# A change to a kernel

A Trainium2 kernel in raw Bass. Each change is traced through the code before it is run; then its result is given, and at the end why.

## The inputs

From the reference program:

~~~python
kernel_name = 'mk_cond_resid_d4_seqx_r4_e3e60c'
~~~

The reference program's inputs, by name, type and shape:

~~~text
x: float32 [8, 256, 1024]
itok_B_0_4: int32 [8]
condB_codebook: float32 [8]
itok_B_0_2: int32 [8]
itok_B_0_7: int32 [8]
L0_cond_weight: float32 [1024, 1024]
L0_cond_lora_A: float32 [5, 1024, 32]
L0_cond_lora_B_w: float32 [1024, 32]
L1_cond_weight: float32 [1024, 1024]
L1_cond_scale_log: float32 [1024, 8, 1]
L1_cond_lora_A: float32 [64, 1024]
L1_cond_lora_B: float32 [1024, 64]
L2_cond_W: float32 [1024, 1024]
L2_cond_lora_A: float32 [5, 1024, 32]
L2_cond_lora_B_w: float32 [1024, 32]
L3_cond_W: float32 [1024, 1024]
L3_cond_Wr: float32 [8, 1024]
L3_cond_A: float32 [8, 16, 1024]
L3_cond_B: float32 [8, 1024, 16]
~~~

## The kernel

This version passes the check below. Parts that the changes do not touch are left out, as marked.

~~~python
from contextlib import ExitStack
from math import factorial
import concourse.bass as bass
from concourse import mybir
ALU = mybir.AluOpType
ACT = mybir.ActivationFunctionType
AX = mybir.AxisListType
F32 = mybir.dt.float32
F32R = mybir.dt.float32r
I32 = mybir.dt.int32
U32 = mybir.dt.uint32
P = 128
# ... lines 13 to 26 left out
def build(nc, x, lab0, codebook, lab2, lab7, W0, A0, B0, W1, scale_log, A1, B1, W2, A2, B2, W3, Wr, A3, B3, out):
# ... lines 28 to 32 left out
    KT = D // P
# ... lines 34 to 46 left out
    NEST = (6, 5, 4, 3)
# ... lines 48 to 95 left out
    with ExitStack() as ctx:
# ... lines 97 to 569 left out
        def _(act):
# ... lines 571 to 581 left out
                if k < 4:
                    act.copy(hg_hi[:, k, 0:HD], w3_at(k)[:, 0:HD]).then_inc(half_hi, 1)
                    act.copy(hg_hi[:, k, HD:D], w3_at(k)[:, HD:D]).then_inc(split_hi, 1)
                else:
                    act.copy(hg_hi[:, k, 0:D], w3_at(k)).then_inc(split_hi, 1)
                if k == 1:
                    act.wait_ge(w_in[0], 16)
                    act.copy(w_hi[:, 0, 2:KT], w_st[:, 0, 2:KT]).then_inc(w_hi_done, 1)
                if k in (3, 4):
                    act.wait_ge(a3_t, k - 2)
                    for bank in ((0, 1), (2,))[k - 3]:
                        k0, k1 = a3_tiles[bank]
                        act.copy(hg_hi[:, k0:k1, C_H:C_LOGIT], a3_at(bank, k0, k1)[:, :, 0:ER]).then_inc(a3_hd, 1)
                if k == 3:
                    act.wait_ge(wr_t, 1)
                    act.copy(hg_hi[:, :, C_LOGIT:C_LOW2], wr_tr[:, :, 0:E]).then_inc(wr_hd, 1)
                if k == 6:
                    act.wait_ge(a1_in, 16)
                    act.copy(a_hi[0:R1], a1_st[0:R1]).then_inc(a1_hd, 1)
            w2_high(1)
            act.wait_ge(a1_hd, 1)
            act.copy(a_hi[R1:2 * R1], a_hi[0:R1].bitcast(F32)).then_inc(a1_hd, 1)
            act.wait_ge(b1_t, 1)
            act.mul(bst[0:R1], aux[0:R1, :], 0.5).then_inc(b1_hd, 1)
            act.wait_ge(small_in, 64)
            act.mul(bs[:, :, 0:R], b2_raw, 0.5).then_inc(b2_hd, 1)
            def copy_delta(n):
                act.wait_ge(ld_done, n + 1)
                if n >= 2:
                    act.wait_ge(w1e_done, n - 1)
                act.copy(ldelta[n % 2][:], aux[:, :]).then_inc(ld_ready, 1)
            def raise_(n, j):
                for h in range(2):
                    ks = slice(h * HALF, (h + 1) * HALF)
                    act.wait_ge(dq_step, 2 * (n * len(NEST) + NEST.index(j)) + h + 1)
                    act.add(q[:, ks], q[:, ks], steps[:, j - 1:j]).then_inc(dq_added, 1)
            def normalise(n):
                act.wait_ge(v_ready, n + 1)
                act.wait_ge(tables, 1)
                for gr in range(G1):
                    at = a_t[:, n, gr * P:(gr + 1) * P]
                    act.activation(at, at, ACT.Copy, scale=rscale[:, n, gr:gr + 1]).then_inc(n_ready, 1)
            def evacuate(dst, slot, row0, rows, width):
                parts = thirds(width)
                part = parts[0][1]
                banks = acc[row0:row0 + rows, slot, :].rearrange("p (n c) -> p n c", n=3)
                even = 3 if width == 3 * part else 2
                last = act.copy(dst[:, 0:even * part].rearrange("p (n c) -> p n c", n=even), banks[:, 0:even, 0:part])
                if even == 2:
                    last.then_inc(acc_part, 1)
                    last = act.copy(dst[:, 2 * part:width], banks[:, 2, 0:width - 2 * part])
                last.then_inc(acc_free, 1)
            def w2_step(t):
                act.wait_ge(acc_done, pass_of(t - 2) + 1)
                w2_high(t)
            def w1_high(n):
                act.wait_ge(w1_t, 2 * (n + 1))
                act.wait_ge(acc_done, pass_of(KT + n - 2) + 1)
                w_high(n, wt[:])
            def out_g(m):
                p = pass_of(m)
                act.wait_ge(acc_done, p + 1)
                evacuate(g[:, m, :], p % 2, 0, P, C_LOW2)
            def out_a(n):
                p = pass_of(KT + n)
                act.wait_ge(acc_done, p + 1)
                evacuate(a_t[:, n, :], p % 2, 0, P, C_A)
            def w0_high(k):
                act.wait_ge(w0_eye, k + 1)
                wait_used(act, KT, k)
                act.copy(hg_hi[:, k, 0:C_A], w0_raw[:, k, 0:C_A]).then_inc(split_hi, 1)
            out_g(0)
            w2_step(2)
            copy_delta(0)
            normalise(0)
            raise_(0, 6)
            copy_delta(1)
            raise_(0, 5)
            w2_step(3)
            raise_(0, 4)
# ... lines 662 to 714 stand in the diff
            raise_(6, 4)
            w1_high(2)
            out_a(0)
            raise_(6, 3)
            normalise(7)
            raise_(7, 6)
            raise_(7, 5)
            w1_high(3)
            out_a(1)
            raise_(7, 4)
            raise_(7, 3)
            w1_high(4)
            out_a(2)
            w1_high(5)
            out_a(3)
            w1_high(6)
            out_a(4)
            w1_high(7)
            out_a(5)
            out_a(6)
            def c_left_high(name, p):
                at = C_LEFT.index((name, p))
                if at >= 4:
                    before, q_ = C_LEFT[at - 4]
                    act.wait_ge(c_step, nth(C_STEPS, C_LAST_USE[before], q_))
                if name[0] != "A":
                    act.wait_ge(c_sum, nth(C_SUMS, name, p))
                act.copy(quartered(c_left(name, p)[0]), c_raw(name, p)).then_inc(c_hd, 1)
            def next_left_high(at):
                c_left_high(*C_LEFT[at])
            def table_high(kind, k):
                end = 2048 * (k + 1) if kind == "m" else 16384 + 4 * C_W * (k + 1)
                wait_used(act, 2 * KT, min(KT - 1, (end - 1) // (4 * C_LOW2)))
                dst, src_ = {"m": (m_hi[:, k], c_block(("B11", "B21")[k // HALF], k % HALF)),
                             "g": (x_hi[:, k, 0:NR], g[:, k, D:C_LOW2]),
                             "a": (x_hi[:, k, NR:], a2_raw[:, k, :])}[kind]
                act.copy(dst, src_).then_inc(table_hd, 1)
            def c_copy(dst, n, name, p, after, cols=slice(0, HD)):
                act.wait_ge(c_step, nth(C_STEPS, after, p))
                act.copy(dst, c_bank(n)[:, cols]).then_inc(c_copied, 1)
            def copy_low_rank(name):
                act.wait_ge(c_step, nth(C_STEPS, name))
                c0, c1 = C_V_COLS[name]
                act.copy(bp[0:R, c0:c1], c_bank(C_V[name])[R:2 * R, 0:c1 - c0]).then_inc(c_copied, 1)
            def c_right_high(op, k):
                if op != "B22":
                    act.wait_ge(c_t_sum, nth(C_T_SUMS, op, k))
                else:
                    act.wait_ge(c_t_sum, nth(C_T_SUMS, "T3", k))
                act.copy(c_right_hi(op, k), c_block(op, k)).then_inc(c_right_hd, 1)
            act.wait_ge(acc_done, 2 * KT)
            act.wait_ge(acc_free, 2 + pass_of(KT + HALF - 1) + 1)
            c_left_high("A11", 0)
            act.wait_ge(a2_in, 16 * LABELS)
            for kind, k in C_TABLES[:-1]:
                table_high(kind, k)
            out_a(7)
            act.wait_ge(acc_free, 2 + 2 * KT + 1)
            c_left_high("A12", 0)
            table_high(*C_TABLES[-1])
            c_left_high("A21", 0)
            c_left_high("A22", 0)
            for p in range(HALF):
                c_copy(c12[:, p], C_X[p], "M1", p, "M1")
                next_left_high(4 * p + 4)
                if p == 0:
                    act.wait_ge(table_split, len(C_TABLES))
                    act.mul(ub[:, :, 0:R], a_t[:, :, D:C_A], 0.5).then_inc(u_hd, 1)
                    act.mul(ub[:, FIRST, 2 * R:3 * R], a_t[:, FIRST, D:C_A], -0.5).then_inc(u_hd, 1)
                    act.wait_ge(u_sum, 1)
                    act.mul(ub[:, SECOND, 2 * R:3 * R], a_t[:, SECOND, D:C_A], 0.5).then_inc(u_hd, 1)
                elif p == 1:
                    c_right_high("T2", 0)
                elif p == 2:
                    c_right_high("T2", 1)
                    c_right_high("T2", 2)
                else:
                    c_right_high("T2", 3)
                    for k in range(HALF):
                        c_right_high("T3", k)
# ... lines 795 to 995 left out
        def _(dve):
# ... lines 997 to 1001 left out
            def w2_low(t):
                w_low(t, w_st[:, t % 2], t + 1)
# ... lines 1004 to 1033 left out
            w2_low(1)
# ... lines 1035 to 1075 left out
                link(dve.tensor_tensor(labf[:, 0:nb], labf[:, 0:nb], labf[:, nb:], ALU.add))
                link(dve.tensor_scalar(labf[:, 0:nb], labf[:, 0:nb], 0.0, LABELS - 1.0, ALU.max, ALU.min))
                dve.tensor_copy(labu[:], labf[:, 0:nb]).then_inc(tables, 1)
                dve.wait_ge(made, 3)
                link(dve.tensor_copy(iota_f[:], iota_i[:]))
                link(dve.tensor_copy(lab7f[:], lab7i[:]))
                for b in range(BATCH):
                    last = dve.tensor_scalar(bias7[:, b, :], iota_f[:], lab7f[:, b:b + 1], 5.0, ALU.is_equal, ALU.mult)
                link(last)
            def split_b2():
                dve.wait_ge(b2_hd, 1)
                dve.scalar_tensor_tensor(out=bs[:, :, R:], in0=b2_raw, scalar=0.5, in1=bs[:, :, 0:R].bitcast(F32),
                                         op0=ALU.mult, op1=ALU.subtract).then_inc(b2_done, 1)
            def nest(x, *js):
                for j in js:
                    for h in range(2):
                        ks = slice(h * HALF, (h + 1) * HALF)
                        n = a_t[:, x, 0:D].rearrange("p (k i) -> p k i", k=KT)[:, ks]
                        if j == NEST[0]:
                            dve.wait_ge(n_ready, G1 * x + HALF * (h + 1))
                            if x:
                                dve.wait_ge(w1e_done, x)
                            dve.tensor_scalar(q[:, ks], n, th(j), steps[:, j:j + 1], ALU.is_gt, ALU.mult).then_inc(dq_step, 1)
                            continue
                        dve.wait_ge(dq_added, 2 * (x * len(NEST) + NEST.index(j + 1)) + h + 1)
                        step = dve.scalar_tensor_tensor(out=q[:, ks], in0=n, scalar=th(j), in1=q[:, ks],
                                                        op0=ALU.is_gt, op1=ALU.mult)
                        if j in NEST:
                            step.then_inc(dq_step, 1)
                        else:
                            link(step)
            def plain(x, j):
                n = a_t[:, x, 0:D].rearrange("p (k i) -> p k i", k=KT)
                link(dve.tensor_scalar(qtmp[:], n, th(j), steps[:, j:j + 1], ALU.is_gt, ALU.mult))
                if j:
                    link(dve.tensor_tensor(q[:], q[:], qtmp[:], ALU.add))
                else:
                    link(dve.scalar_tensor_tensor(out=q[:], in0=qtmp[:], scalar=book[:, 0:1], in1=q[:],
                                                  op0=ALU.add, op1=ALU.add))
            def finish_w1(x):
                dve.wait_ge(ld_eye, x + 1)
                at = row(x).rearrange("p (a k q) -> p k a q", a=QUARTERS, q=Q)
                for k in range(KT):
                    last = dve.scalar_tensor_tensor(
                        out=at[:, k], in0=q[:, k].rearrange("p (a q) -> p a q", a=QUARTERS), scalar=scale[:, x, k:k + 1],
                        in1=ldelta[x % 2][:, k * P:(k + 1) * P].rearrange("p (a q) -> p a q", a=QUARTERS),
                        op0=ALU.mult, op1=ALU.add)
                last.then_inc(w1e_done, 1)
            def turn_w1(n):
                dve.wait_ge(w_split, splits(KT + n - 1))
                dve.wait_ge(wq_in, 16 * (n + 1))
                for half in range(2):
                    ks = slice(half * HALF, (half + 1) * HALF)
                    dve.transpose(wt[:].rearrange("p k (c r) -> p c k r", r=Q)[:, :, ks].bitcast(U32),
                                  wq[:].rearrange("p (c k q) -> p c k q", c=QUARTERS, q=Q)[:, :, ks].bitcast(U32)
                                  ).then_inc(w1_t, 1)
            def add_delta(x):
                dve.wait_ge(w1_in[x], 16)
                dve.wait_ge(ld_ready, x + 1)
                dve.tensor_tensor(row(x), row(x), ldelta[x % 2][:], ALU.add).then_inc(v_ready, 1)
            def add_bp(rows, slot, psum_rows, width):
                for bank, (c0, c1) in enumerate(thirds(width)):
                    last = dve.tensor_tensor(bp[rows, c0:c1], acc[psum_rows, slot, bank * BANK:bank * BANK + c1 - c0],
                                             bp[rows, c0:c1], ALU.add)
                    if bank < 2:
                        last.then_inc(bp_part, 1)
                last.then_inc(bp_added, 1)
            def w1_low(n):
                w_low(n, wt[:], KT + n + 1)
            def w0_low(k):
                dve.wait_ge(split_hi, KT + k + 1)
                dve.tensor_tensor(hg_lo[:, k, 0:C_A], w0_raw[:, k, 0:C_A], hg_hi[:, k, 0:C_A].bitcast(F32),
                                  ALU.subtract).then_inc(h_ready, 1)
            w2_low(2)
            split_b2()
            add_delta(0)
            nest(0, 6, 5)
            add_delta(1)
            nest(0, 4, 3, 2)
            plain(0, 1)
# ... lines 1156 to 1210 stand in the diff
            w1_low(2)
            nest(6, 3, 2)
            turn_w1(3)
            plain(6, 1)
            plain(6, 0)
            finish_w1(6)
            nest(7, 6, 5, 4)
            w1_low(3)
            nest(7, 3, 2)
            turn_w1(4)
            plain(7, 1)
            plain(7, 0)
            finish_w1(7)
            w1_low(4)
            turn_w1(5)
            w1_low(5)
            turn_w1(6)
            w1_low(6)
            turn_w1(7)
            w1_low(7)
            def add_or_take(dst, a, b, op, sem_):
                dve.tensor_tensor(dst, a, b, op).then_inc(sem_, 1)
            def c_left_low(at):
                name, p = C_LEFT[at]
                hi, lo = c_left(name, p)
                dve.wait_ge(c_hd, at + 1)
                dve.tensor_tensor(quartered(lo), c_raw(name, p), quartered(hi).bitcast(F32), ALU.subtract).then_inc(c_split, 1)
            def table_low(kind, k):
                dve.wait_ge(table_hd, C_TABLES.index((kind, k)) + 1)
                dst, src_, high = {"m": (m_lo[:, k], c_block(("B11", "B21")[k // HALF], k % HALF), m_hi[:, k]),
                                   "g": (x_lo[:, k, 0:NR], g[:, k, D:C_LOW2], x_hi[:, k, 0:NR]),
                                   "a": (x_lo[:, k, NR:], a2_raw[:, k, :], x_hi[:, k, NR:])}[kind]
                dve.tensor_tensor(dst, src_, high.bitcast(F32), ALU.subtract).then_inc(table_split, 1)
            def c_right_sums(k):
                add_or_take(ct1[:, k], c_block("B12", k), c_block("B11", k), ALU.subtract, c_t_sum)
                dve.wait_ge(c_t_sum, nth(C_T_SUMS, "T1", k))
                add_or_take(ct2[:, k], c_block("B22", k), ct1[:, k], ALU.subtract, c_t_sum)
                add_or_take(c_block("T3", k), c_block("B22", k), c_block("B12", k), ALU.subtract, c_t_sum)
                dve.wait_ge(c_t_sum, nth(C_T_SUMS, "T2", k))
                add_or_take(ct4[:, k], c_block("B21", k), ct2[:, k], ALU.subtract, c_t_sum)
            def c_right_low(op, k):
                dve.wait_ge(c_right_hd, nth(C_RIGHT, op, k))
                dve.tensor_tensor(c_right_lo(op, k), c_block(op, k), c_right_hi(op, k).bitcast(F32),
                                  ALU.subtract).then_inc(c_right_split, 1)
            def low_rank_low(ks, c, scalar, n):
                dve.wait_ge(u_hd, n)
                dve.scalar_tensor_tensor(out=ub[:, ks, c + R:c + 2 * R], in0=a_t[:, ks, D:C_A], scalar=scalar,
                                         in1=ub[:, ks, c:c + R].bitcast(F32), op0=ALU.mult,
                                         op1=ALU.subtract).then_inc(u_done, 1)
            def c_add(name, p, dst, n, step, other):
                dve.wait_ge(c_step, nth(C_STEPS, step, p))
                dve.wait_ge(c_copied, nth(C_COPIED, other, p))
                src_ = {"M1": c12, "U2": c12, "U3": c21}[other][:, p]
                add_or_take(dst[:, p], c_bank(n), src_, ALU.add, c_added)
            def add_low_rank(name):
                dve.wait_ge(c_copied, nth(C_COPIED, name))
                c0, c1 = C_V_COLS[name]
                add_or_take(bp[0:R, c0:c1], c_bank(C_V[name])[0:R, 0:c1 - c0], bp[0:R, c0:c1], ALU.add, c_added)
            def c_finish(name, p):
                if name == "M5":
                    c_add("C22", p, c22, C_Z[p], "M5", "U3")
                else:
                    c_add("C12", p, c12, C_Z[p], "M3", "U2")
            def first_sums(k):
                dve.wait_ge(c_added, nth(C_ADDED, "C12", k))
                add_or_take(t1[:, k], c12[:, k], c11[:, k], ALU.subtract, t_sum)
                dve.wait_ge(t_sum, sum_count("T1", k))
                add_or_take(t2[:, k], operand("B22", k), t1[:, k], ALU.subtract, t_sum)
            def third_sum(k):
                dve.wait_ge(t_sum, sum_count("T1", k))
                add_or_take(operand("T3", k), operand("B22", k), operand("T3", k), ALU.subtract, t3_sum)
            def fourth_sum(k):
                dve.wait_ge(c_copied, nth(C_COPIED, "C21", k))
                dve.wait_ge(t_sum, sum_count("T2", k))
                add_or_take(operand("T4", k), operand("B21", k), operand("T2", k), ALU.subtract, t4_sum)
            def right_low(op, k):
                if op in ("B21", "T2"):
                    dve.wait_ge(t4_sum, k + 1)
                if op == "B22":
                    dve.wait_ge(t3_sum, k + 1)
# ... lines 1291 to 1930 left out
~~~

## The check

Each version is built for the chip and then run in the instruction-level simulator with its race detector on. The run must end, and the outputs must be finite and agree with the reference within bounds. A version can fail by a data race, a semaphore race, a deadlock, NaN or inf, wrong values, a read of memory that it has not written, or a refusal by the build. The simulator fills memory that was never written with NaN and refuses most reads of bytes that still belong to an earlier tile.

## Change 1, to the kernel above

~~~diff
--- before.py
+++ after.py
@@ -662,53 +662,51 @@
             out_g(1)
             raise_(0, 3)
             normalise(1)
+            w2_step(4)
             raise_(1, 6)
+            out_g(2)
             raise_(1, 5)
-            w2_step(4)
             raise_(1, 4)
-            out_g(2)
             raise_(1, 3)
             copy_delta(2)
             normalise(2)
-            raise_(2, 6)
             w2_step(5)
-            raise_(2, 5)
             out_g(3)
-            raise_(2, 4)
-            raise_(2, 3)
+            for j in NEST:
+                raise_(2, j)
             copy_delta(3)
             normalise(3)
             w2_step(6)
-            raise_(3, 6)
             out_g(4)
-            raise_(3, 5)
-            raise_(3, 4)
-            raise_(3, 3)
+            for j in NEST:
+                raise_(3, j)
             copy_delta(4)
             normalise(4)
             w2_step(7)
             out_g(5)
             for j in NEST:
                 raise_(4, j)
+            w1_high(0)
             copy_delta(5)
             out_g(6)
             normalise(5)
-            w1_high(0)
             act.wait_ge(acc_done, B2_PASS + 1)
             evacuate(bp[R:2 * R, :], B2_PASS % 2, 0, R, C_LOW2)
+            for k in range(3):
+                w0_high(k)
             raise_(5, 6)
+            w0_high(3)
+            w0_high(4)
             raise_(5, 5)
+            w0_high(5)
+            raise_(5, 4)
+            w0_high(6)
+            w0_high(7)
             copy_delta(6)
-            raise_(5, 4)
-            w0_high(0)
-            raise_(5, 3)
-            for k in range(1, 5):
-                w0_high(k)
-            normalise(6)
-            for k in range(5, KT):
-                w0_high(k)
             w1_high(1)
             out_g(7)
+            raise_(5, 3)
+            normalise(6)
             raise_(6, 6)
             raise_(6, 5)
             copy_delta(7)
@@ -1156,55 +1154,55 @@
             w2_low(3)
             plain(0, 0)
             finish_w1(0)
-            nest(1, 6, 5, 4, 3, 2)
+            nest(1, 6, 5)
             w2_low(4)
+            nest(1, 4, 3, 2)
             add_delta(2)
             plain(1, 1)
+            w2_low(5)
             plain(1, 0)
             finish_w1(1)
             nest(2, 6, 5, 4, 3, 2)
-            w2_low(5)
             add_delta(3)
+            w2_low(6)
             plain(2, 1)
             plain(2, 0)
             finish_w1(2)
-            nest(3, 6, 5)
-            w2_low(6)
-            nest(3, 4, 3, 2)
+            nest(3, 6, 5, 4, 3, 2)
             add_delta(4)
+            w2_low(7)
             plain(3, 1)
             plain(3, 0)
             finish_w1(3)
-            nest(4, 6, 5)
-            w2_low(7)
-            nest(4, 4, 3, 2)
+            nest(4, 6, 5, 4)
             turn_w1(0)
+            nest(4, 3, 2)
             add_delta(5)
+            w1_low(0)
             plain(4, 1)
-            plain(4, 0)
-            finish_w1(4)
-            w1_low(0)
             turn_w1(1)
-            nest(5, 6, 5)
             dve.wait_ge(acc_free, 2 + B2_PASS + 1)
             dve.wait_ge(acc_part, B2_PASS + 1)
             add_bp(slice(R, 2 * R), B2_PASS % 2, slice(R, 2 * R), C_LOW2)
-            add_delta(6)
+            plain(4, 0)
+            w0_low(0)
+            finish_w1(4)
+            w0_low(1)
+            w0_low(2)
+            nest(5, 6)
+            w0_low(3)
+            w0_low(4)
+            nest(5, 5)
+            w0_low(5)
             nest(5, 4)
-            w0_low(0)
-            nest(5, 3)
-            w0_low(1)
-            nest(5, 2)
-            w0_low(2)
-            w0_low(3)
-            plain(5, 1)
-            w0_low(4)
-            w0_low(5)
-            plain(5, 0)
             w0_low(6)
             w0_low(7)
+            add_delta(6)
+            nest(5, 3, 2)
+            w1_low(1)
+            plain(5, 1)
+            plain(5, 0)
             finish_w1(5)
-            w1_low(1)
             turn_w1(2)
             nest(6, 6, 5, 4)
             add_delta(7)
~~~

### Trace

1. The diff, hunk by hunk.
   - ScalarE, rows 1 to 3: `w2_step(4)` goes ahead of `raise_(1, 6)`, `out_g(2)` after it, and `w2_step(5)`/`out_g(3)` ahead of all `raise_(2, j)`. `w2_step(6)`/`out_g(4)` stay ahead of `raise_(3, j)`. Touched, among others: `w_hi`, `g`, `acc`, `acc_done`, `acc_free`, `dq_step`.
   - ScalarE, rows 4 to 6: `w1_high(0)` goes ahead of `copy_delta(5)`, and all `w0_high` blocks ahead of `copy_delta(6)`. `raise_(5, 3)` and `normalise(6)` go behind `out_g(7)`. Touched, among others: `hg_hi`, `ldelta`, `split_hi`.
   - VectorE: among others, `w2_low(4..7)`, `turn_w1(0)`, `w1_low(0)`, `turn_w1(1)`, `add_bp`, `plain(4, 0)`, `finish_w1(4)`, `w0_low(k)`, `w1_low(1)` and `add_delta(6)` change place. No buffer, shape, operand or semaphore is new.

2. Are counted semaphores still met in the order their waits assume? Evacuations run `out_g(0)` to `out_g(6)`, then `B2_PASS`, `out_g(7)`, `out_a(0)`, as before the change. The final `acc_free` wait, `2 + 2 * KT + 1`, means 17 passes. With `B2_PASS` at 7 and `pass_of(7)` at 8, `acc_free >= 10` still names the B2 evacuation. `acc_part >= 8` counts seven `out_g` and B2. `w2_low` runs 1 to 7 and then `w1_low(0)`, `(1)`; `w0_high` and `w0_low` run 0 to 7. `copy_delta`, `add_delta` and `finish_w1` each keep ascending rows. Every count keeps its meaning.

3. Row 1. ScalarE: `normalise(1)`, `w2_step(4)` (`acc_done >= 3`), `raise_(1,6)`, `out_g(2)`, `raise_(1,5)`. VectorE: `finish_w1(0)`, `nest(1,6,5)`, `w2_low(4)`, `nest(1,4,3,2)`, `add_delta(2)`. Pass 2 needs `out_g(0)` and the split of block 2; both precede. `nest(1,5)` needs `dq_added` from `raise_(1,6)`, which needs only `nest(1,6)`. `w2_low(4)` follows `w2_high(4)`, already issued. No cycle.

4. Row 2. `add_delta(2)` needs `ld_ready >= 3`, from `copy_delta(2)`, which needs `w1e_done >= 1`; row 0 is finished. VectorE now meets `w2_low(5)` between `plain(1,1)` and `plain(1,0)`. It needs `w2_step(5)`, behind `normalise(2)` (`v_ready >= 3`, met by the earlier `add_delta(2)`) and pass 3, which has `out_g(1)` and `w2_low(3)`. Then `finish_w1(1)`, `nest(2,...)`. `copy_delta(3)` needs `w1e_done >= 2`: met. It closes on these lines.

5. Rows 3 and 4. `w2_low(6)` follows `add_delta(3)`; ScalarE gives `normalise(3)`, `w2_step(6)`, whose pass 4 needs `out_g(2)` and `w2_low(4)`. `w2_low(7)` follows `add_delta(4)`; `w2_step(7)` needs pass 5, which has `out_g(3)` and `w2_low(5)`. `raise_(3, j)` stand behind `out_g(4)`, and pass 4 waits for none of them. Closed.

6. Middle trip: row 4 into row 5. VectorE: `nest(4,6,5,4)`, `turn_w1(0)`, `nest(4,3,2)`, `add_delta(5)`, `w1_low(0)`. ScalarE: four `raise_(4,j)`, `w1_high(0)`, `copy_delta(5)`, `out_g(6)`, `normalise(5)`, B2. `w1_high(0)` wants `w1_t >= 2`, given by `turn_w1(0)`, and `acc_done >= 7`, given by pass 6, which needs `out_g(4)` and `w2_low(6)`. `copy_delta(5)` wants `w1e_done >= 4`: rows 0 to 3 are done. `add_delta(5)` follows, then `normalise(5)`. One point depends on the PE stream: if the PE computed delta 6 ahead of pass 6, it could want `copy_delta(5)` before that pass. The PE lines are left out; nothing printed places it there.

7. Can `wt` be overwritten while still read? `turn_w1(1)` waits `w_split >= splits(KT)`, the split of W1 row 0, and `w1_low(0)` stands ahead of it. `turn_w1(2)` has `w1_low(1)` ahead. `w1_low(n)` itself follows `w1_high(n)`. Its `wq_in >= 32` now comes before `finish_w1(4)`. `turn_w1(0)` needs nothing of row 4 in either version, and row 1 is finished long before, but the DMA stream's exact order is left out.

8. `add_bp` before `plain(4,0)`: VectorE waits `acc_free >= 10`; ScalarE reaches B2's evacuation after `normalise(5)`, fed by `add_delta(5)`, already issued. B2 pass 7 uses slot 1, freed by `out_g(5)`; pass 8 uses slot 0, freed by `out_g(6)`. `bp[R:2R]` is written before the read through that same wait. The Trainium skill's PSUM page calls for ordering engines by bank; here the addition reads slot 1 while pass 8 writes slot 0. The gate on pass 9 is in omitted lines.

9. Last trip: W0 and row 5. ScalarE: `w0_high(0..2)`, `raise_(5,6)`, `w0_high(3,4)`, `raise_(5,5)`, `w0_high(5)`, `raise_(5,4)`, `w0_high(6,7)`, `copy_delta(6)`. VectorE: `w0_low(0)`, `finish_w1(4)`, `w0_low(1,2)`, `nest(5,6)`, `w0_low(3,4)`, `nest(5,5)`, `w0_low(5)`, `nest(5,4)`, `w0_low(6,7)`, `add_delta(6)`. `w0_low(k)` wants `split_hi >= KT + k + 1`; for k = 3 that is `w0_high(3)`, behind `raise_(5,6)`, which needs `nest(5,6)`, ahead of `w0_low(3)`. For k = 5 it is behind `raise_(5,5)`, needing `nest(5,5)`, ahead. For k = 6 it is behind `raise_(5,4)`, needing `nest(5,4)`, ahead. The pairs interleave without a knot. `q` is rewritten by `nest(5,6)` only after `w1e_done >= 5`.

10. `hg_hi[:, k]` is still overwritten only after `wait_used(act, KT, k)`, and VectorE writes `hg_lo[:, k]` only after that copy's increment. Pass 8 needs `w2_low(7)` and `out_g(6)`, both earlier, so moving W0 up costs waiting and no overwrite.

11. `copy_delta(6)` wants `w1e_done >= 5`: `finish_w1(4)` stands after `w0_low(0)` only. Then `w1_high(1)` wants `w1_t >= 4` and pass 8, then `out_g(7)`, `raise_(5,3)`. VectorE's `nest(5,3,2)` gives step 3 and waits for `raise_(5,3)`; no printed wait of `w1_high(1)` or `out_g(7)` needs `nest(5,2)`. `normalise(6)` has `add_delta(6)`. Next, `w1_low(1)`, `finish_w1(5)`, `nest(6,6)`; `copy_delta(7)` wants `w1e_done >= 6`: met.

12. Does a producer outside these streams need the old order? `w0_eye` and `ld_eye` come from omitted lines. If one queue served `ld_eye` for row 6 before `w0_eye`, `add_delta(6)` would now be late. The printed lines do not show it.

13. Weighing. On the printed lines each wait has its increment earlier on the other engine, and each overwrite its guard. The riskiest new access is the earlier `w0_high(k)` over `hg_hi`, closed by `wait_used(act, KT, k)`. A deadlock through omitted PE, DMA or eye streams remains the chief doubt; the forecast is that the version passes.

Verdict before the run: it passes the check (chance of passing: 73 in 100).

### Result

The version passed the check.

## Why change 1 passed

A near version deadlocked:

~~~text
DeadlockException: Deadlock detected!
simulate(): machine quiescent with 18 timeline(s) still parked — deadlock:
  core 0 I-108: parked on SemWait { wait: SyncWait { sync_type: semaphore, id: 164, ant_name: Some("w_split"), wait_mode: sem_ge_imm, wait_value: Some(7), wait_reg: None }, receive_overhead_ns: 0 }
  core 0 I-1769: parked on SemWait { wait: SyncWait { sync_type: semaphore, id: 163, ant_name: Some("w_hi_done"), wait_mode: sem_ge_imm, wait_value: Some(7), wait_reg: None }, receive_overhead_ns: 7 }
[cut]
~~~

From that version to this one:

~~~diff
--- before.py
+++ after.py
@@ -1164,12 +1164,12 @@
             finish_w1(1)
             nest(2, 6, 5, 4, 3, 2)
+            add_delta(3)
             w2_low(6)
-            add_delta(3)
             plain(2, 1)
             plain(2, 0)
             finish_w1(2)
             nest(3, 6, 5, 4, 3, 2)
+            add_delta(4)
             w2_low(7)
-            add_delta(4)
             plain(3, 1)
             plain(3, 0)
~~~

The tightest place is the order of `add_delta` and `w2_low` on VectorE. ScalarE now runs `copy_delta(3)`, `normalise(3)`, `w2_step(6)`. `normalise(3)` waits `v_ready >= 4`, and the fourth increment comes from `add_delta(3)`. VectorE issues `add_delta(3)` ahead of `w2_low(6)`, so ScalarE can reach the high part that `w2_low(6)` needs. `add_delta(4)` likewise stands ahead of `w2_low(7)`: `w2_step(7)` is behind `normalise(4)`, which waits `v_ready >= 5`.

The near version swapped both pairs. There `w2_low(6)` waits for `w2_step(6)`, that for `normalise(3)`, that for `add_delta(3)`, and this one sits behind `w2_low(6)` on the same in-order queue: a cycle. The message shows `w_hi_done` parked at 7. `w2_low(6)` passes `t + 1`, which is 7, so I-1769 is likely that wait; the body of `w_low` is left out. I-108, parked on `w_split` at 7, likely waits for the same split. The cut part would hold ScalarE's wait. The second pair would have closed a cycle of the same form through `normalise(4)`, but was not reached (not run).

The rule comes from the code's waits and, for in-order VectorE, from the PSUM skill page's statement that its queue is strict FIFO. The before-kernel also issued `add_delta(3)` and `add_delta(4)` first.

On a chip. No chip run of this version is shown, and a pass in the simulator leaves that open.

The trace in hindsight. The forecast was right. Step 5 decided it with "`w2_low(6)` follows `add_delta(3)`" and "`w2_low(7)` follows `add_delta(4)`", and named `normalise(3)` as the link; step 4 did the same for `add_delta(2)` and `w2_low(5)`. Step 1 is false in "`w2_step(6)`/`out_g(4)` stay ahead of `raise_(3, j)`": before the change `out_g(4)` stood after `raise_(3, 6)`. Step 13 called `w0_high(k)` the riskiest new access and a deadlock through left-out streams the chief doubt; the near run deadlocked on the `add_delta` and `w2_low` order of the printed streams. Steps 6, 7, 8, 10 and 12 rested partly on left-out PE, DMA, eye or `wait_used` lines. The pass settles in the simulator the doubts on the delta 6 order, the `wq_in` order, the gate on pass 9 and the eye order.

To carry over. When a change moves instructions on two in-order queues, check for each moved consumer that no increment its producer queue must first receive is issued behind that consumer, as with `add_delta(3)`, `normalise(3)`, `w2_step(6)` and `w2_low(6)`.
